# A change to a kernel

A Trainium2 kernel in raw Bass. Each change is traced through the code before it is run; then its result is given, and at the end why.

## The inputs

From the reference program:

~~~python
kernel_name = 'mk_decoder_postln_d1_seqx_r4_21fa3b'
~~~

The reference program's inputs, by name, type and shape:

~~~text
x: float32 [4, 512, 256]
ctx_1024: float32 [4, 1024, 256]
L0_attn_ln_gamma: float32 [256]
L0_attn_ln_beta: float32 [256]
L0_attn_q_gamma: float32 [64]
L0_attn_k_gamma: float32 [64]
L0_attn_w_q: float32 [256, 256]
L0_attn_w_k: float32 [256, 256]
L0_attn_w_v: float32 [256, 256]
L0_attn_w_o: float32 [256, 256]
L0_attn_b_o: float32 [256]
L0_xattn_cos: float32 [1024, 32]
L0_xattn_sin: float32 [1024, 32]
L0_xattn_ln_lat_g: float32 [256]
L0_xattn_ln_lat_b: float32 [256]
L0_xattn_ln_ctx_g: float32 [256]
L0_xattn_ln_ctx_b: float32 [256]
L0_xattn_Wq: float32 [256, 1024]
L0_xattn_Wkv: float32 [256, 2048]
L0_xattn_Wo: float32 [1024, 256]
L0_xattn_bo: float32 [256]
L0_ffn_g1: float32 [256]
L0_ffn_Wq: float32 [256, 256]
L0_ffn_Wdkv: float32 [256, 128]
L0_ffn_Wuk: float32 [128, 256]
L0_ffn_Wuv: float32 [128, 256]
L0_ffn_Wo: float32 [256, 256]
L0_ffn_g2: float32 [256]
L0_ffn_gate_w: float32 [256, 8]
L0_ffn_w1: float32 [8, 256, 512]
L0_ffn_w2: float32 [8, 512, 256]
~~~

## The kernel

This version passes the check below. Parts that the changes do not touch are left out, as marked.

~~~python
from contextlib import ExitStack
import numpy as np
import concourse.bass as bass
from concourse import mybir
ALU = mybir.AluOpType
ACT = mybir.ActivationFunctionType
AX = mybir.AxisListType
F32 = mybir.dt.float32
F32R = mybir.dt.float32r
I32 = mybir.dt.int32
BF16 = mybir.dt.bfloat16
P = 128
B, S, D = 4, 512, 256
KD = D // P
TB = S // P
NT = B * TB
UP = 16
RSQRT_MAGIC = 0x5F3759DF
def as32(ap):
    return ap.bitcast(F32)
class Chain:
    def __init__(self, eng, sem):
        self.eng, self.sem, self.n, self.base = eng, sem, 0, 0
    def start(self, base):
        self.n, self.base = 0, base
    def step(self, ins):
        self.n += 1
        ins.then_inc(self.sem, 1)
        self.eng.wait_ge(self.sem, UP + self.base + self.n)
# ... lines 30 to 37 left out
class Semaphores:
    def __init__(self, nc, ctx, names):
        self.of = {n: ctx.enter_context(nc.semaphore(n)) for n in names}
# ... lines 41 to 43 left out
class Scope:
    def __init__(self, nc, ctx, tag, sems):
        self.nc, self.ctx, self.tag, self.sems = nc, ctx, tag, sems
    def sb(self, name, shape, dt=F32):
        return self.ctx.enter_context(self.nc.sbuf_tensor(f"{self.tag}_{name}", shape, dt))
    def ps(self, name, shape, dt=F32):
        return self.ctx.enter_context(self.nc.psum_tensor(f"{self.tag}_{name}", shape, dt))
    def sem(self, name):
        return self.sems.of[f"{self.tag}_{name}"]
    def dma_sem(self, name):
        return self.ctx.enter_context(self.nc.semaphore(f"{self.tag}_{name}"))
def tile_of(x, t, n=1):
    return x[:, bass.ds(t, n), :]
def flat(ap):
    return ap.rearrange("p a n -> p (a n)")
# ... lines 59 to 61 left out
        last = nc.vector.bn_stats(st[:, i, :], x)
# ... lines 63 to 65 left out
        last = nc.vector.bn_aggr(mv[:, i, :], st[:, i, :])
    ch.step(last)
def layer_norm_stats(nc, ch, tiles, st, mv, rstd, tmp, eps):
    row_stats(nc, ch, tiles, st, mv, tmp)
    ch.step(nc.vector.tensor_scalar_add(mv[:, 0:len(tiles), 1], mv[:, 0:len(tiles), 1], eps))
    newton_rsqrt(nc, ch, rstd[:, 0:len(tiles)], mv[:, 0:len(tiles), 1], tmp[:, 0:len(tiles)], None)
LN_STEPS = 3 + RSQRT_STEPS
class Fills:
    def __init__(self, items, by_act):
        self.items = items
        self.no = {f: n for n, f in enumerate(items)}
        self.act = [sum(map(by_act, items[:n])) for n in range(len(items) + 1)]
        self.dve = [n - a for n, a in enumerate(self.act)]
        self.count = len(items)
        assert self.count % 2 == 0
AH, AD = 4, 64
# ... lines 82 to 89 stand in the diff
        w_lo = sc.sb("w_lo", [P, KD, 3 * D], F32R)
        wo = sc.sb("wo", [P, KD, D])
        g_in = sc.sb("g_in", [P, KD])
        b_in = sc.sb("b_in", [P, KD])
        gam = sc.sb("gam", [P, AG, AD])
        bo = sc.sb("bo", [P, D])
        st = sc.sb("st", [P, NT, 6])
        mv = sc.sb("mv", [P, NT, 2])
        rstd = sc.sb("rstd", [P, NT])
        tmp = sc.sb("tmp", [P, TB * AG])
# ... lines 100 to 107 left out
        v_next = sc.sb("v_next", [P, TB, D])
# ... lines 109 to 115 left out
        w_st = prob[:, 0:3, :].rearrange("p a n -> p (a n)").rearrange("p (k n) -> p k n", k=KD)
        pT = sc.sb("pT", [P, 2, TB, S])
        oT = sc.sb("oT", [P, KD, S])
        p_tp = sc.ps("p_tp", [P, 2, S])
        p_s = sc.ps("p_s", [P, 3, S])
# ... lines 121 to 128 stand in the diff
        qkv_full, qkv_free = sc.sem("qkv_full"), sc.sem("qkv_free")
        stacked = sc.sem("stacked")
        s_full, max_ready, exp_ready, norm_ready = (sc.sem(n) for n in ("s_full", "max_ready", "exp_ready", "norm_ready"))
        av_done, o_free = sc.sem("av_done"), sc.sem("o_free")
        y_full, y_added, v_ready = sc.sem("y_full"), sc.sem("y_added"), sc.sem("v_ready")
        N_ST = 3 * AH
        UN = AH * TB
# ... lines 136 to 141 left out
        first = Fills([f for u in sorted(next_fills) for f in next_fills[u]], by_act)
# ... lines 143 to 150 left out
        def _(sp):
            sp.dma_start(X[:, 0:NT, :], x_dram.rearrange("b (i p) d -> p (b i) d", p=P)).then_inc(x_loaded, 16)
            for n, w in enumerate((wqT, wkT, wvT)):
                sp.dma_start(w_st[:, :, n * D:(n + 1) * D], w.rearrange("(k p) n -> p k n", p=P)).then_inc(loaded, 16)
            sp.dma_start(wo[:, :, :], woT.rearrange("(k p) n -> p k n", p=P)).then_inc(loaded, 16)
            with nc.allow_non_contiguous_dma("small vectors"):
                sp.dma_start(g_in[:, :], ln_g.rearrange("(k p) -> p k", p=P)).then_inc(loaded, 16)
                sp.dma_start(b_in[:, :], ln_b.rearrange("(k p) -> p k", p=P)).then_inc(loaded, 16)
            for h in range(AG):
# ... lines 160 to 172 stand in the diff
                plan, _, act0, dve0 = c
                n = plan.no[f]
                pe.wait_ge(tp_free_act, UP + act0 + plan.act[max(n - 1, 0)])
                pe.wait_ge(tp_free_dve, UP + dve0 + plan.dve[max(n - 1, 0)])
                return p_tp[:, n % 2, :]
            def emptied(c, f):
                plan, _, act0, dve0 = c
                n = plan.no[f]
                pe.wait_ge(tp_free_act, UP + act0 + plan.act[n + 1])
                pe.wait_ge(tp_free_dve, UP + dve0 + plan.dve[n + 1])
# ... lines 183 to 209 left out
            def attention(b, more):
# ... lines 211 to 245 left out
                for i in range(TB):
                    bank = (p_s[:, 2, :], p_o)[i // 2]
                    cols = slice((i % 2) * D, (i % 2 + 1) * D)
                    for k in range(KD):
                        last = nc.tensor.matmul(bank[:, cols], oT[:, k, i * P:(i + 1) * P], wo[:, k, :], start=(k == 0), stop=(k == KD - 1))
# ... lines 251 to 259 stand in the diff
                turn(START, f, 0)
            emptied(START, ("ST", N_ST - 1))
            with pe.Fori(0, B - 1) as b:
                attention(b, True)
            attention(B - 1, False)
        @block.scalar
        def _(act):
            def out_of_bank(c, f, b):
# ... lines 268 to 275 left out
                elif f[0] == "ST":
                    act.wait_ge(s_full, UP + b * UN)
                    ins = nc.scalar.activation(stT[:, f[1], :], bank, ACT.Copy)
                else:
                    act.wait_ge(av_done, UP + b * AH + f[1] - 1)
                    ins = nc.scalar.activation(pT[:, f[1] % 2, f[2], :], bank, ACT.Copy)
                ins.then_inc(tp_free_act, 1)
            def qkv_out(i, b):
                act.wait_ge(qkv_full, UP + b * TB + i + 1)
                if i == 0:
                    act.wait_ge(stacked, UP + b)
                    act.wait_ge(v_ready, UP + b)
                nc.scalar.activation(sq[:, i, :], p_qk[:, :], ACT.Square)
                nc.scalar.activation(qk[:, i, :], p_qk[:, :], ACT.Copy)
                nc.scalar.activation(v_next[:, i, :], p_v[:, 0:D], ACT.Copy).then_inc(qkv_free, 1)
            def attention(b, more):
                c = counts(b, more)
                def pair_out(k):
                    act.wait_ge(av_done, UP + b * AH + 2 * k + 2)
                    act.wait_ge(y_full, UP + b * TB)
                    nc.scalar.activation(oT[:, k, :], p_o[:, :], ACT.Copy).then_inc(o_free, 1)
                for u in range(UN + 3):
                    if u < UN:
                        act.wait_ge(max_ready, UP + b * UN + u + 1)
                        act.wait_ge(av_done, UP + b * AH + u // TB - 2)
# ... lines 301 to 304 left out
                    if more:
                        for f in next_fills.get(u, []):
                            out_of_bank(c, f, b + 1)
                        if QKV_AT <= u < QKV_AT + TB:
                            qkv_out(u - QKV_AT, b + 1)
                    if u - 2 == TURN_AT[1]:
# ... lines 311 to 316 stand in the diff
                qkv_out(i, 0)
            for f in first.items[KD:]:
                out_of_bank(START, f, 0)
            with act.Fori(0, B - 1) as b:
                attention(b, True)
            attention(B - 1, False)
        @block.vector
        def _(dve):
            ch = Chain(dve, dve_steps)
# ... lines 326 to 381 left out
            def add_bias(t0, t1):
                ch.step(nc.vector.tensor_tensor(X[:, t0:t1, :], X[:, t0:t1, :], bo[:, :].unsqueeze(1).broadcast_to([P, t1 - t0, D]), ALU.add))
            def out_stats(t0, t1):
                layer_norm_stats(nc, ch, [X[:, t, :] for t in range(t0, t1)], st, mv, rstd, tmp, 1e-5)
            def out_norm(t0, t1):
                for t in range(t0, t1):
                    last = nc.vector.tensor_scalar(X[:, t, :], X[:, t, :], mv[:, t - t0, 0:1], rstd[:, t - t0:t - t0 + 1], ALU.subtract, ALU.mult)
                ch.step(last)
            def attention(b, more):
                c = counts(b, more)
                DONE = NT - TB
# ... lines 393 to 396 left out
                for u in range(UN + 3):
# ... lines 398 to 425 left out
                    else:
                        if u == 2:
                            add_bias(0, DONE)
                        if u == 4:
                            out_stats(0, DONE)
                        if u == 7:
                            out_norm(0, DONE)
                for i in range(TB):
                    dve.wait_ge(y_full, UP + b * TB + i // 2 * 2 + 2)
                    xi = flat(tile_of(X, b * TB + i))
                    bank = (p_s[:, 2, :], p_o)[i // 2]
# ... lines 437 to 456 stand in the diff
            stack_high()
            stack_low()
# ... lines 459 to 465 stand in the diff
                assert ch.n == loop_steps, (ch.n, loop_steps)
            ch.start(first_steps + (B - 1) * loop_steps)
            attention(B - 1, False)
            add_bias(NT - TB, NT)
            out_stats(NT - TB, NT)
            out_norm(NT - TB, NT)
XH, XD = 16, 64
XP = XH // 2
SC = 1024
CT = SC // P
# ... lines 476 to 492 stand in the diff
        bo = sc.sb("bo", [P, D])
# ... lines 494 to 500 stand in the diff
        rstd = sc.sb("rstd", [P, NL])
        tmp = sc.sb("tmp", [P, NL])
# ... lines 503 to 506 left out
        kv = sc.sb("kv", [P, 2, CT, 2 * P])
        t1 = sc.sb("t1", [P, 4, 2, XD])
        t2 = sc.sb("t2", [P, 4, 2, XD])
        stk = sc.sb("stk", [P, 2, CT, 2, P])
        kT = sc.sb("kT", [P, 2, SC], F32R)
        qT = sc.sb("qT", [P, 2, 2, S], F32R)
        ex = sc.sb("ex", [P, 4, 2, S])
        acc = sc.sb("acc", [P, 2, S])
# ... lines 515 to 528 stand in the diff
        p_bg = sc.ps("p_bg", [P, 2, S])
        m = {n: sc.sem(n) for n in XA_SEMS} | {n: sc.dma_sem(n) for n in XA_DMA_SEMS}
# ... lines 531 to 534 left out
        for p in range(XP):
# ... lines 536 to 545 left out
        NU = XP * PC
        LAST = NU - PC
# ... lines 548 to 555 left out
        no = {f: i for i, f in enumerate(order)}
        act_by = [sum(map(by_act, order[:i + 1])) for i in range(NF)]
        dve_by = [sum(map(by_dve, order[:i + 1])) for i in range(NF)]
        NA, NV = act_by[-1], dve_by[-1]
        assert NF % 2 == 0
# ... lines 561 to 573 stand in the diff
                    sp.dma_start(b_in[:, n, :], bb.rearrange("(k p) -> p k", p=P)).then_inc(m["c_loaded"], 16)
# ... lines 575 to 583 stand in the diff
                    for j in range(2):
                        sp.dma_start(as32(wqd[:, h % 2, :, j * XD:(j + 1) * XD]),
                                     as32(wq[:, :, :, h * XD:(h + 1) * XD].rearrange("p a k n -> p (a k) n"))).then_inc(wqd_loaded[h % 2], 16)
                    if prefetch and h == 2:
                        sp.wait_ge(m["cx_used"], UP + b + 1)
                        sp.dma_start(cx[:, :, :], ctx_dram[bass.ds(b + 1, 1), :, :].rearrange("b (t p) d -> p (b t) d", p=P))\
                            .then_inc(m["cx_loaded"], 16)
# ... lines 591 to 597 stand in the diff
            ROPES = 2 * XP
            with pool.Fori(0, B) as b:
                for r in range(ROPES):
                    p, q = divmod(r, 2)
                    pool.wait_ge(m["rot_ready"], UP + b * ROPES + r + 1)
                    nc.gpsimd.tensor_tensor(t1[:, :, :, 0:32], t1[:, :, :, 0:32], t2[:, :, :, 32:64], ALU.add)
                    nc.gpsimd.tensor_tensor(t1[:, :, :, 32:64], t1[:, :, :, 32:64], t2[:, :, :, 0:32], ALU.add).then_inc(m["kr_ready"], 1)
# ... lines 605 to 607 left out
                    nc.gpsimd.tensor_tensor(stk[:, p % 2, t, :, XD:P], t1[:, :, :, :], stk[:, p % 2, t, :, 0:XD], ALU.subtract)\
                        .then_inc(m["stk_ready"], 1)
        ROPES = 2 * XP
# ... lines 611 to 617 stand in the diff
                pe.wait_ge(m["bg_dve"], UP + b * NV + (dve_by[n - 2] if n >= 2 else dve_by[NF + n - 2] - NV))
                return p_bg[:, n % 2, :]
            def product(out, x, w, halves):
                steps = [(x[i], w[j], k) for i, j in halves for k in range(KD)]
                for n, (xx, ww, k) in enumerate(steps):
# ... lines 623 to 715 left out
            with pe.Fori(0, B - 1) as b:
                batch(b, True)
            batch(B - 1, False)
# ... lines 719 to 726 stand in the diff
                n = no[f]
                act.wait_ge(m["bg_full"], UP + b * NF + n + 1)
                src = p_bg[:, n % 2, :]
                if f[0] == "T":
                    i = f[1]
                    if i < 4:
                        k, t = divmod(4 * i, CT)
# ... lines 734 to 796 left out
            with act.Fori(0, B - 1) as b:
                batch(b, True)
            batch(B - 1, False)
# ... lines 800 to 815 stand in the diff
                    return
                n = no[f]
                dve.wait_ge(m["bg_full"], UP + b * NF + n + 1)
# ... lines 819 to 832 left out
            def rotate(r, b):
# ... lines 834 to 839 left out
                nc.vector.tensor_tensor(t2[:, :, :, :], k4, s2[:, t, :].unsqueeze(2).broadcast_to([P, 4, 2, XD]), ALU.mult)\
                    .then_inc(m["rot_ready"], 1)
            def recip(k, j, b):
                cols = slice(j * (S // 2), (j + 1) * (S // 2))
                dve.wait_ge(m["sum_full"], UP + b * XH + 2 * k + 2)
                dve.wait_ge(m["oT_ready"], UP + b * XP + k)
                nc.vector.reciprocal(rcp[:, cols], p_sum[:, cols]).then_inc(m["sum_used"], 1)
            def divide(k, b):
                dve.wait_ge(m["sum_used"], UP + b * 2 * XP + 2 * k + 2)
                dve.wait_ge(m["o_out"], UP + b * XP + k + 1)
# ... lines 850 to 859 stand in the diff
            def stats_done():
                n = CT + TB
                nc.vector.memset(tmp[:, 0:1], 0.0)
                for i in range(n):
                    last = nc.vector.bn_aggr(mv[:, i, :], st[:, i, :])
                ch.step(last)
                ch.step(nc.vector.tensor_scalar_add(mv[:, 0:n, 1], mv[:, 0:n, 1], 1e-5))
# ... lines 867 to 873 left out
            def split_high(b):
                dve.wait_ge(m["bg_act"], UP + b * NA + act_by[5])
                dve.wait_ge(m["bg_dve"], UP + b * NV + dve_by[5])
                dve.wait_ge(m["bg_full"], UP + b * NF + 6)
                nc.vector.tensor_copy(lT_hi[:, :, :], lT).then_inc(m["cx_used"], 1)
                ch.step(nc.vector.tensor_copy(cT_hi[:, :, :], cT))
            def split_low():
# ... lines 881 to 887 stand in the diff
                        dve.wait_ge(m["exp_ready"], UP + b * NU + u + 1)
                        e = ex[:, u % 4, :, :]
                        nc.vector.tensor_scalar(e, e, LO, HI, ALU.max, ALU.min).then_inc(m["clipped"], 1)
                        dve.wait_ge(m["clipped"], UP + b * NU + u + 1)
                        if c >= 1:
                            base = b * 3 * XH + 3 * h
                            if c == 1:
                                dve.wait_ge(m["esum_ready"], UP + b * XH + h)
                                first = ex[:, (u - 1) % 4, :, :]
                            else:
                                dve.wait_ge(m["added"], UP + base + c - 1)
                                first = acc[:, :, :]
# ... lines 900 to 913 left out
                    if more:
# ... lines 915 to 920 left out
                        if u == LAST + 1:
                            dve.wait_ge(m["bg_full"], UP + (b + 1) * NF)
                            normalise(range(CT, CT + TB), b + 1).then_inc(m["normed"], 1)
                        for f in next_fills.get(u, []):
                            evacuate(f, b + 1)
                        if u == LAST + 4:
# ... lines 927 to 932 stand in the diff
                if more:
                    rotate(0, b + 1)
                    rotate(1, b + 1)
                    for f in first_fills[11:13]:
                        evacuate(f, b + 1)
                for i, x in enumerate(latents(b)):
# ... lines 939 to 971 stand in the diff
LG = LH // 4
MASKED = -1e30
KEPT = TB * (TB + 1) // 2 * P
FIRST = [i * (i + 1) // 2 * P for i in range(TB)]
# ... lines 976 to 982 stand in the diff
def latent_attention(nc, sems, X, ident, x2_dram, g_dram, w_q, w_dkv, w_uk, w_uv, w_o):
    with ExitStack() as ctx:
        sc = Scope(nc, ctx, "la", sems)
        w_hi = sc.sb("w_hi", [P, KD, D + LAT], F32R)
        w_lo = sc.sb("w_lo", [P, KD, D + LAT], F32R)
        u_hi = sc.sb("u_hi", [P, 2 * D], F32R)
        u_lo = sc.sb("u_lo", [P, 2 * D], F32R)
        wo = sc.sb("wo", [P, LG, D])
        g_in = sc.sb("g_in", [P, KD])
        st = sc.sb("st", [P, TB, 6])
        mv = sc.sb("mv", [P, TB, 2])
        rstd = sc.sb("rstd", [P, TB])
        tmp = sc.sb("tmp", [P, TB])
# ... lines 996 to 1000 left out
        ch_ = sc.sb("ch", [P, S], F32R)
# ... lines 1002 to 1015 left out
        w_st = flat(pT0[:, 0, :, :])[:, 0:KD * (D + LAT)].rearrange("p (k n) -> p k n", k=KD)
        u_st = pT0[:, 1, 0, :]
        pT = [pT0[:, :, :, :], big[:, 0:4 * 3 * S].rearrange("p (h t n) -> p h t n", h=4, t=3)]
        oT = sc.sb("oT", [P, LG, S])
# ... lines 1020 to 1024 left out
        m = {n: sc.sem(n) for n in LA_SEMS} | {n: sc.dma_sem(n) for n in LA_DMA_SEMS}
        T2, T3 = KD, KD + 2 * LP
        FILLS = T3 + 3 * LH
        HALF = FILLS // 2
        assert FILLS % 2 == 0
# ... lines 1030 to 1035 stand in the diff
        def _(sp):
            sp.dma_start(w_st[:, :, 0:D], w_q.rearrange("(k p) n -> p k n", p=P)).then_inc(m["loaded"], 16)
            sp.dma_start(w_st[:, :, D:D + LAT], w_dkv.rearrange("(k p) n -> p k n", p=P)).then_inc(m["loaded"], 16)
            sp.dma_start(u_st[:, 0:D], w_uk).then_inc(m["loaded"], 16)
            sp.dma_start(u_st[:, D:2 * D], w_uv).then_inc(m["loaded"], 16)
# ... lines 1041 to 1055 stand in the diff
            pool.wait_ge(m["pool_steps"], UP + 5)
            nc.gpsimd.affine_select(out=mask_b[:, :], in_=mask_b[:, :], compare_op=ALU.is_ge, fill=MASKED, base=0,
                                    pattern=[[-1, P]], channel_multiplier=1).then_inc(m["pool_steps"], 1)
            nc.gpsimd.affine_select(out=ident_b[:, :], in_=ident_b[:, :], compare_op=ALU.not_equal, fill=1.0, base=0,
                                    pattern=[[-1, P]], channel_multiplier=1).then_inc(m["pool_steps"], 1)
            with pool.Fori(0, B) as b:
                for h in range(LH):
                    pool.wait_ge(m["exp_ready"], UP + b * 3 * LH + 3 * h + 3)
                    pool.wait_ge(m["inverted"], UP + b * LH + h + 1)
                    pr = prob[:, h % NB_P, FIRST[TB - 1]:KEPT]
# ... lines 1066 to 1074 stand in the diff
                    return p_tp[:, n % 2, :]
                def emptied(n):
                    pe.wait_ge(m["tp_free_act"], UP + b * HALF + (n + 1) // 2)
                    pe.wait_ge(m["tp_free_dve"], UP + b * HALF + n // 2)
                pe.wait_ge(m["xn_ready"], UP + b + 1)
                for kk in range(KD):
                    bank = fill(kk)
                    for i in range(TB):
# ... lines 1083 to 1088 stand in the diff
                last.then_inc(m["c_full"], 1)
                for i in range(TB):
                    for n, (x, w, kk) in enumerate(steps):
# ... lines 1092 to 1095 left out
                for i in range(TB):
                    if i >= 2:
                        pe.wait_ge(m["qkv_free"], UP + b * (TB + 2) + i + 1)
                    for n, (x, w) in enumerate(((ch_, u_hi), (ch_, u_lo), (cl_, u_hi))):
# ... lines 1100 to 1105 stand in the diff
                    for i in range(TB):
                        last = nc.tensor.transpose(bank[:, i * P:(i + 1) * P], src[:, i, a % LP, :], ident[:, :])
                    last.then_inc(m["tp_full"], 1)
# ... lines 1109 to 1129 left out
                def values(g, j):
# ... lines 1131 to 1138 left out
                    if j == TB - 1:
                        last.then_inc(m["av_done"], 1)
# ... lines 1141 to 1146 left out
                    if s >= LAG + 4:
                        values((s - LAG) // 4 - 1, (s - LAG) % 4)
                for j in range(TB):
# ... lines 1150 to 1155 stand in the diff
                                                start=(g == 0), stop=(g == LG - 1))
# ... lines 1157 to 1163 stand in the diff
                nc.scalar.activation(xT[:, 0, :], p_tp[:, 0, :], ACT.Identity, scale=g_in[:, 0:1]).then_inc(m["tp_free_act"], 1)
                act.wait_ge(m["c_full"], UP + b + 1)
                nc.scalar.activation(cT[:, :], p_o[:, :], ACT.Copy).then_inc(m["o_free"], 1)
                act.wait_ge(m["qkv_full"], UP + b * (TB + 1) + 1)
                for n in range(2):
                    nc.scalar.activation(q[:, n:TB:2, :], p_s[:, n, :].rearrange("p (a d) -> p a d", a=2), ACT.Copy, scale=LD ** -0.5)\
                        .then_inc(m["qkv_free"], 1)
# ... lines 1171 to 1193 left out
                for s in range(LH + LAG):
# ... lines 1195 to 1206 left out
                    if s >= LAG + 8 and (s - LAG) % 4 == 0:
                        g = (s - LAG) // 4 - 2
                        act.wait_ge(m["av_done"], UP + b * LG + g + 1)
                        nc.scalar.activation(oT[:, g, :], p_o[:, :], ACT.Copy).then_inc(m["o_free"], 1)
                for g in range(LG - 2, LG):
                    act.wait_ge(m["av_done"], UP + b * LG + g + 1)
                    nc.scalar.activation(oT[:, g, :], p_o[:, :], ACT.Copy).then_inc(m["o_free"], 1)
# ... lines 1214 to 1227 stand in the diff
                ch.step(nc.vector.scalar_tensor_tensor(mv[:, :, 1], mv[:, :, 1], 1e-6, tmp[:, :], ALU.add, ALU.add))
                newton_rsqrt(nc, ch, rstd[:, :], mv[:, :, 1], tmp[:, :], None)
                for i in range(TB):
                    last = nc.vector.tensor_scalar(xn[:, i, :], xs[i], rstd[:, i:i + 1], None, ALU.mult)
                last.then_inc(m["xn_ready"], 1)
                dve.wait_ge(m["tp_full"], UP + b * FILLS + 2)
                nc.vector.tensor_scalar(xT[:, 1, :], p_tp[:, 1, :], g_in[:, 1:2], None, ALU.mult).then_inc(m["tp_free_dve"], 1)
                dve.wait_ge(m["tp_free_act"], UP + b * HALF + 1)
                dve.wait_ge(m["tp_free_dve"], UP + b * HALF + 1)
                ch.step(nc.vector.tensor_copy(xh[:, :, :], xT[:, :, :]))
                nc.vector.tensor_tensor(xl[:, :, :], xT[:, :, :], as32(xh[:, :, :]), ALU.subtract).then_inc(m["xs_ready"], 1)
# ... lines 1239 to 1285 left out
                        nc.vector.tensor_copy(pT[h // 4 % 2][:, h % 4, n, c0:S], p_tp[:, 1, c0:S]).then_inc(m["tp_free_dve"], 1)
# ... lines 1287 to 1304 left out
NE, EH = 8, 512
EC = EH // P
NB = NT // TB
ME_SEMS = ("dve_steps", "iota_ready", "xn_ready", "tp_full", "tp_free", "ts_ready", "lg_full", "diff_ready",
# ... lines 1309 to 1311 left out
def experts(nc, sems, X, ident, x2_dram, g_dram, gate_w, w1, w2, comb_dram, out):
    with ExitStack() as ctx:
        sc = Scope(nc, ctx, "me", sems)
# ... lines 1315 to 1317 left out
        st = sc.sb("st", [P, NT, 6])
        mv = sc.sb("mv", [P, NT, 2])
        rstd = sc.sb("rstd", [P, NT])
        tmp = sc.sb("tmp", [P, NT])
# ... lines 1322 to 1332 left out
        w_st = sc.sb("w_st", [P, 2, KD * EH])
        w_hi = sc.sb("w_hi", [P, 2, 2, KD * EH], F32R)
        w_lo = sc.sb("w_lo", [P, 2, 2, KD * EH], F32R)
# ... lines 1336 to 1345 left out
        w_loaded = m["w_loaded"]
        cb_loaded = [sc.dma_sem(f"cb_loaded{i}") for i in range(2)]
        NC = NB * EC
# ... lines 1349 to 1445 left out
        def _(dve):
# ... lines 1447 to 1490 left out
            STEPS = 2 + 4 * NC
            with dve.Fori(0, NE // 2) as ep:
# ... lines 1493 to 1498 left out
                    nc.vector.tensor_tensor(w_lo[:, j, :, :], w_st[:, :, :], as32(w_hi[:, j, :, :]), ALU.subtract).then_inc(m["w_split"], 1)
                def add(j, nb):
                    dve.wait_ge(m["y_full"], UP + ep * 2 * NB + j * NB + nb + 1)
                    xb = X[:, nb * TB:(nb + 1) * TB, :]
                    nc.vector.tensor_tensor(xb, p_y[:, nb % 2, :, :].rearrange("p a (c d) -> p (a c) d", d=D), xb, ALU.add).then_inc(m["y_added"], 1)
# ... lines 1504 to 1526 left out
def program(nc, x, w, out, until=9):
    with ExitStack() as ctx:
        X = ctx.enter_context(nc.sbuf_tensor("X", [P, NT, D], F32))
        ident = ctx.enter_context(nc.sbuf_tensor("ident", [P, P], F32))
        id_ready = ctx.enter_context(nc.semaphore("id_ready"))
        stored = ctx.enter_context(nc.semaphore("stored"))
        sems = Semaphores(nc, ctx, [f"{tag}_{n}" for tag, names in (("sa", SA_SEMS), ("xa", XA_SEMS), ("la", LA_SEMS), ("me", ME_SEMS))
                                    for n in names])
        with nc.Block() as block:
            @block.sync
            def _(sp):
                sems.raise_all(sp)
            @block.gpsimd
            def _(pool):
                nc.gpsimd.memset(ident[:, :], 0.0).then_inc(id_ready, 1)
# ... lines 1542 to 1553 stand in the diff
        if until >= 4:
            comb_dram = nc.dram_tensor("comb", [NE, NT * P], F32).ap()
            experts(nc, sems, X, ident, x2_dram, w["L0_ffn_g2"], w["L0_ffn_gate_w"], w["L0_ffn_w1"], w["L0_ffn_w2"], comb_dram, out)
            return
        with nc.Block() as block:
            @block.sync
            def _(sp):
                sp.dma_start(out.rearrange("b (i p) d -> p (b i) d", p=P), X[:, 0:NT, :]).then_inc(stored, 16)
# ... lines 1562 to 1579 left out
~~~

## The check

Each version is built for the chip and then run in the instruction-level simulator with its race detector on. The run must end, and the outputs must be finite and agree with the reference within bounds. A version can fail by a data race, a semaphore race, a deadlock, NaN or inf, wrong values, a read of memory that it has not written, or a refusal by the build. The simulator fills memory that was never written with NaN and refuses most reads of bytes that still belong to an earlier tile.

## Change 1, to the kernel above

~~~diff
--- before.py
+++ after.py
@@ -82,8 +82,8 @@
 AG = 2 * AH
 SA_SEMS = ("split_done", "dve_steps", "xn_ready", "xs_ready", "tp_full", "tp_free_act", "tp_free_dve", "qkv_full",
            "qkv_free", "stacked", "s_full", "max_ready", "exp_ready", "norm_ready", "av_done", "o_free", "y_full",
-           "y_added", "v_ready")
-def self_attention(nc, sems, X, ident, x_dram, ln_g, ln_b, q_g, k_g, wqT, wkT, wvT, woT, b_o):
+           "y_added", "v_ready", "later_split", "w_high")
+def self_attention(nc, sems, X, ident, later, ctx_dram, w_kv, w_q, x_dram, ln_g, ln_b, q_g, k_g, wqT, wkT, wvT, woT, b_o):
     with ExitStack() as ctx:
         sc = Scope(nc, ctx, "sa", sems)
         w_hi = sc.sb("w_hi", [P, KD, 3 * D], F32R)
@@ -121,8 +121,9 @@
         p_qk = sc.ps("p_qk", [P, S])
         p_v = sc.ps("p_v", [P, S])
         p_o = sc.ps("p_o", [P, S])
-        loaded, x_loaded = sc.dma_sem("loaded"), sc.dma_sem("x_loaded")
-        split_done = sc.sem("split_done")
+        loaded, x_loaded, later_loaded = sc.dma_sem("loaded"), sc.dma_sem("x_loaded"), sc.dma_sem("later_loaded")
+        later_split = sc.sem("later_split")
+        w_high, split_done = sc.sem("w_high"), sc.sem("split_done")
         dve_steps = sc.sem("dve_steps")
         xn_ready, xs_ready = sc.sem("xn_ready"), sc.sem("xs_ready")
         tp_full, tp_free_act, tp_free_dve = sc.sem("tp_full"), sc.sem("tp_free_act"), sc.sem("tp_free_dve")
@@ -160,13 +161,35 @@
                 g = q_g if h < AH else k_g
                 sp.dma_start(gam[:, h, :], g.unsqueeze(0).broadcast_to([P, AD])).then_inc(loaded, 16)
             sp.dma_start(bo[:, :], b_o.unsqueeze(0).broadcast_to([P, D])).then_inc(loaded, 16)
+            for n in range(3):
+                if n > 0:
+                    sp.wait_ge(later_split, UP + 2 * n)
+                if n < KD:
+                    for j in range(2):
+                        rows = w_kv[n * P:(n + 1) * P, j * XH * XD:(j + 1) * XH * XD]
+                        sp.dma_start(later.staged.rearrange("p (a n) -> p a n", a=XP)[:, :, j * P:(j + 1) * P],
+                                     rows.rearrange("p (a n) -> p a n", a=XP)).then_inc(later_loaded, 16)
+                else:
+                    sp.dma_start(later.staged.rearrange("p (k n) -> p k n", k=KD), w_q.rearrange("(k p) n -> p k n", p=P)).then_inc(later_loaded, 16)
+            sp.wait_ge(later_split, UP + 6)
+            sp.dma_start(later.cx[:, :, :], ctx_dram[0].rearrange("(t p) d -> p t d", p=P)).then_inc(later_loaded, 16)
+            sp.wait_ge(later_loaded, 32 * KD + 32)
         LOADS = 16 * (7 + AG)
         @block.gpsimd
         def _(pool):
+            pool.wait_ge(w_high, UP + 1)
+            nc.gpsimd.tensor_tensor(w_lo[:, :, :], w_st, as32(w_hi[:, :, :]), ALU.subtract).then_inc(split_done, 1)
             with pool.Fori(0, B) as b:
                 pool.wait_ge(qkv_free, UP + (b + 1) * TB)
                 pool.wait_ge(av_done, UP + b * AH)
                 nc.gpsimd.tensor_copy(v[:, :, :], v_next[:, :, :]).then_inc(v_ready, 1)
+            parts = [(later.wkv_hi[:, k, :, :], later.wkv_lo[:, k, :, :], later.staged.rearrange("p (a n) -> p a n", a=XP)) for k in range(KD)]
+            parts += [(later.wq[:, 0, :, :], later.wq[:, 1, :, :], later.staged.rearrange("p (k n) -> p k n", k=KD))]
+            for n, (high, low, whole) in enumerate(parts):
+                pool.wait_ge(later_loaded, 32 * (n + 1) if n < KD else 32 * KD + 16)
+                nc.gpsimd.tensor_copy(high, whole).then_inc(later_split, 1)
+                pool.wait_ge(later_split, UP + 2 * n + 1)
+                nc.gpsimd.tensor_tensor(low, whole, as32(high), ALU.subtract).then_inc(later_split, 1)
         @block.tensor
         def _(pe):
             def fill(c, f):
@@ -251,9 +274,9 @@
                     last.then_inc(y_full, 1)
                 if more:
                     emptied(c, ("ST", N_ST - 1))
-            pe.wait_ge(split_done, UP + 1)
             for f in first.items[0:KD]:
                 turn(START, f, 0)
+            pe.wait_ge(split_done, UP + 1)
             for i in range(TB):
                 qkv(i, 0)
             for f in first.items[KD:]:
@@ -311,6 +334,7 @@
                         pair_out(0)
                 pair_out(AH // 2 - 1)
             act.wait_ge(loaded, LOADS)
+            nc.scalar.activation(w_hi[:, :, :], w_st, ACT.Copy).then_inc(w_high, 1)
             for f in first.items[0:KD]:
                 out_of_bank(START, f, 0)
             for i in range(TB):
@@ -437,20 +461,18 @@
                     last = nc.vector.tensor_tensor(xi, bank[:, (i % 2) * D:(i % 2 + 1) * D], xi, ALU.add)
                 last.then_inc(y_added, 1)
                 dve.wait_ge(y_added, UP + b + 1)
-            dve.wait_ge(loaded, LOADS)
             dve.wait_ge(x_loaded, 16)
             ch.start(0)
-            ch.step(nc.vector.tensor_copy(w_hi[:, :, :], w_st))
-            ch.step(nc.vector.tensor_scalar(gam[:, 0:AH, :], gam[:, 0:AH, :], AD ** -0.5, None, ALU.mult))
-            nc.vector.tensor_tensor(w_lo[:, :, :], w_st, as32(w_hi[:, :, :]), ALU.subtract).then_inc(split_done, 1)
             layer_norm_stats(nc, ch, [X[:, t, :] for t in range(NT)], st, mv, rstd, tmp, 1e-5)
             BEFORE = ch.n
             normalised(0)
+            dve.wait_ge(loaded, LOADS)
             for f in first.items[0:KD]:
                 out_of_bank(START, f, 0)
             split_rows(START)
             for i in range(TB):
                 square_sums(i, 0)
+            ch.step(nc.vector.tensor_scalar(gam[:, 0:AH, :], gam[:, 0:AH, :], AD ** -0.5, None, ALU.mult))
             rms()
             scale_heads()
             gains()
@@ -459,7 +481,7 @@
             stack_twice()
             for f in first.items[KD:]:
                 out_of_bank(START, f, 0)
-            first_steps, loop_steps = ch.n, ch.n - BEFORE + UN
+            first_steps, loop_steps = ch.n, ch.n - BEFORE - 1 + UN
             with dve.Fori(0, B - 1) as b:
                 ch.start(first_steps + b * loop_steps)
                 attention(b, True)
@@ -476,17 +498,23 @@
 HC = CT // 2
 PC = 2 * HC
 CLIP = 11.0
-XA_SEMS = ("cx_used", "w_split", "dve_steps", "normed", "xs_ready", "bg_full", "bg_act", "bg_dve", "rot_ready",
+XA_SEMS = ("cx_used", "dve_steps", "normed", "xs_ready", "bg_full", "bg_act", "bg_dve", "rot_ready",
            "kr_ready", "khi_ready", "stk_ready", "pool_steps", "s_full", "exp_ready", "clipped", "y_added", "added",
            "esum_ready", "sum_full", "sum_used", "av_done", "o_out", "oT_ready", "y_full")
-XA_DMA_SEMS = ("w_loaded", "c_loaded", "cx_loaded")
-def cross_attention(nc, sems, X, ident, ctx_dram, cos, sin, lat_g, lat_b, ctx_g, ctx_b, w_q, w_kv, w_o, b_o):
+XA_DMA_SEMS = ("c_loaded", "cx_loaded")
+class CrossWeights:
+    def __init__(self, nc, ctx, sems):
+        sc = Scope(nc, ctx, "xw", sems)
+        self.wq = sc.sb("wq", [P, 2, KD, XH * XD], F32R)
+        self.wkv_hi = sc.sb("wkv_hi", [P, KD, XP, 2 * P], F32R)
+        self.wkv_lo = sc.sb("wkv_lo", [P, KD, XP, 2 * P], F32R)
+        self.cx = sc.sb("cx", [P, CT, D])
+        self.staged = flat(self.cx[:, :, :])
+def cross_attention(nc, sems, X, ident, weights, ctx_dram, cos, sin, lat_g, lat_b, ctx_g, ctx_b, w_o, b_o):
     with ExitStack() as ctx:
         sc = Scope(nc, ctx, "xa", sems)
-        wq = sc.sb("wq", [P, 2, KD, XH * XD], F32R)
+        wq, wkv_hi, wkv_lo, cx = weights.wq, weights.wkv_hi, weights.wkv_lo, weights.cx
         wqd = sc.sb("wqd", [P, 2, 2 * KD, P], F32R)
-        wkv_hi = sc.sb("wkv_hi", [P, KD, XP, 2 * P], F32R)
-        wkv_lo = sc.sb("wkv_lo", [P, KD, XP, 2 * P], F32R)
         wo = sc.sb("wo", [P, XP, D])
         g_in = sc.sb("g_in", [P, 2, KD])
         b_in = sc.sb("b_in", [P, 2, KD])
@@ -494,7 +522,6 @@
         c2 = sc.sb("c2", [P, CT, XD])
         s2 = sc.sb("s2", [P, CT, XD])
         ones = sc.sb("ones", [P, XD])
-        cx = sc.sb("cx", [P, CT, D])
         NL = max(CT + TB, NT)
         st = sc.sb("st", [P, NL, 6])
         mv = sc.sb("mv", [P, NL, 2])
@@ -515,14 +542,10 @@
         esum = sc.sb("esum", [P, S])
         rcp = sc.sb("rcp", [P, S])
         oT = sc.sb("oT", [P, XP, S])
-        ex_flat = ex[:, :, :, :].rearrange("p a b n -> p (a b n)")
-        oT_flat = oT[:, :, :].rearrange("p a n -> p (a n)")
         stk_flat = [stk[:, j, :, :, :].rearrange("p t h n -> p (t h n)") for j in range(2)]
         cT = stk_flat[0].rearrange("p (k n) -> p k n", k=KD)
         lT = stk_flat[1][:, 0:KD * S].rearrange("p (k n) -> p k n", k=KD)
         ln = stk_flat[1][:, KD * S:KD * S + TB * D].rearrange("p (i d) -> p i d", d=D)
-        wkv_st = oT_flat.rearrange("p (k a n) -> p k a n", k=KD, a=XP)
-        wq_st = ex_flat[:, 0:KD * XH * XD].rearrange("p (k n) -> p k n", k=KD)
         p_s = sc.ps("p_s", [P, 2, 2, S])
         p_o = sc.ps("p_o", [P, S])
         p_sum = sc.ps("p_sum", [P, S])
@@ -561,13 +584,6 @@
         block = ctx.enter_context(nc.Block())
         @block.sync
         def _(sp):
-            for k in range(KD):
-                rows = w_kv[k * P:(k + 1) * P, :]
-                for j in range(2):
-                    sp.dma_start(wkv_st[:, k, :, j * P:(j + 1) * P],
-                                 rows[:, j * XH * XD:(j + 1) * XH * XD].rearrange("p (a n) -> p a n", a=XP)).then_inc(m["w_loaded"], 16)
-            sp.dma_start(wq_st, w_q.rearrange("(k p) n -> p k n", p=P)).then_inc(m["w_loaded"], 16)
-            sp.dma_start(wo[:, :, :], w_o.rearrange("(k p) n -> p k n", p=P)).then_inc(m["w_loaded"], 16)
             with nc.allow_non_contiguous_dma("small vectors"):
                 for n, (g, bb) in enumerate(((ctx_g, ctx_b), (lat_g, lat_b))):
                     sp.dma_start(g_in[:, n, :], g.rearrange("(k p) -> p k", p=P)).then_inc(m["c_loaded"], 16)
@@ -575,9 +591,8 @@
                 for j in range(2):
                     sp.dma_start(c2[:, :, j * 32:(j + 1) * 32], cos.rearrange("(t p) d -> p t d", p=P)).then_inc(m["c_loaded"], 16)
                     sp.dma_start(s2[:, :, j * 32:(j + 1) * 32], sin.rearrange("(t p) d -> p t d", p=P)).then_inc(m["c_loaded"], 16)
+            sp.dma_start(wo[:, :, :], w_o.rearrange("(k p) n -> p k n", p=P)).then_inc(m["c_loaded"], 16)
             sp.dma_start(bo[:, :], b_o.unsqueeze(0).broadcast_to([P, D])).then_inc(m["c_loaded"], 16)
-            sp.dma_start(cx[:, :, :], ctx_dram[0].rearrange("(t p) d -> p t d", p=P)).then_inc(m["cx_loaded"], 16)
-            sp.wait_ge(m["w_split"], UP + 1)
             def query_weights(b, prefetch):
                 for h in range(XH):
                     sp.wait_ge(m["bg_full"], UP + b * NF + (no[("Q", h - 2)] if h >= 2 else no[("Q", XH + h - 2)] - NF) + 1)
@@ -591,7 +606,7 @@
             with sp.Fori(0, B - 1) as b:
                 query_weights(b, True)
             query_weights(B - 1, False)
-        W_LOADS, C_LOADS = 16 * (2 * KD + 2), 16 * 9
+        C_LOADS = 16 * 10
         @block.gpsimd
         def _(pool):
             nc.gpsimd.memset(ones[:, :], 1.0).then_inc(m["pool_steps"], 1)
@@ -611,7 +626,6 @@
         @block.tensor
         def _(pe):
             pe.wait_ge(m["pool_steps"], UP + 1)
-            pe.wait_ge(m["w_split"], UP + 2)
             def fill(f, b):
                 n = no[f]
                 pe.wait_ge(m["bg_act"], UP + b * NA + (act_by[n - 2] if n >= 2 else act_by[NF + n - 2] - NA))
@@ -719,8 +733,6 @@
         @block.scalar
         def _(act):
             act.wait_ge(m["c_loaded"], C_LOADS)
-            act.wait_ge(m["w_loaded"], W_LOADS)
-            act.wait_ge(m["w_split"], UP + 2)
             def evacuate(f, b):
                 if not by_act(f):
                     return
@@ -800,16 +812,6 @@
         @block.vector
         def _(dve):
             ch = Chain(dve, m["dve_steps"])
-            dve.wait_ge(m["c_loaded"], C_LOADS)
-            dve.wait_ge(m["w_loaded"], W_LOADS)
-            nc.vector.tensor_copy(wq[:, 0, :, :], wq_st)
-            nc.vector.tensor_scalar(s2[:, :, 32:64], s2[:, :, 32:64], -1.0, None, ALU.mult)
-            ch.step(nc.vector.tensor_copy(wkv_hi[:, :, :, :], wkv_st))
-            nc.vector.tensor_tensor(wq[:, 1, :, :], wq_st, as32(wq[:, 0, :, :]), ALU.subtract).then_inc(m["w_split"], 1)
-            for k in range(KD):
-                last = nc.vector.tensor_tensor(wkv_lo[:, k, :, :], wkv_st[:, k, :, :], as32(wkv_hi[:, k, :, :]), ALU.subtract)
-            last.then_inc(m["w_split"], 1)
-            dve.wait_ge(m["w_split"], UP + 2)
             LO, HI = float(np.exp(np.float32(-CLIP))), float(np.exp(np.float32(CLIP)))
             def evacuate(f, b):
                 if not by_dve(f):
@@ -850,10 +852,10 @@
                 nc.vector.tensor_tensor(oT[:, k, :], oT[:, k, :], rcp[:, :], ALU.mult).then_inc(m["oT_ready"], 1)
             def latents(b):
                 return [flat(tile_of(X, b * TB + i)) for i in range(TB)]
-            def stats(n, b):
+            def stats(n, b, first=False):
                 nc.vector.memset(tmp[:, 0:1], 0.0)
-                if n == 0:
-                    dve.wait_ge(m["cx_loaded"], b * 16 + 16)
+                if n == 0 and not first:
+                    dve.wait_ge(m["cx_loaded"], b * 16)
                 for i in range(4 * n, 4 * n + 4):
                     last = nc.vector.bn_stats(st[:, i, :], cx[:, i, :] if i < CT else latents(b)[i - CT])
                 ch.step(last)
@@ -881,7 +883,16 @@
                 nc.vector.tensor_tensor(lT_lo[:, :, :], lT, as32(lT_hi[:, :, :]), ALU.subtract)
                 nc.vector.tensor_tensor(cT_lo[:, :, :], cT, as32(cT_hi[:, :, :]), ALU.subtract).then_inc(m["xs_ready"], 1)
             STEPS = 3 + 2 + RSQRT_STEPS + 1
+            def add_bias(t0, t1):
+                ch.step(nc.vector.tensor_tensor(X[:, t0:t1, :], X[:, t0:t1, :], bo[:, :].unsqueeze(1).broadcast_to([P, t1 - t0, D]), ALU.add))
+            def out_stats(t0, t1):
+                layer_norm_stats(nc, ch, [X[:, t, :] for t in range(t0, t1)], st, mv, rstd, tmp, 1e-5)
+            def out_norm(t0, t1):
+                for t in range(t0, t1):
+                    last = nc.vector.tensor_scalar(X[:, t, :], X[:, t, :], mv[:, t - t0, 0:1], rstd[:, t - t0:t - t0 + 1], ALU.subtract, ALU.mult)
+                ch.step(last)
             def batch(b, more):
+                DONE = NT - TB
                 for u in range(NU + 2):
                     h, c = divmod(u, HC)
                     if u < NU:
@@ -927,6 +938,13 @@
                             split_high(b + 1)
                         if u == LAST + 5:
                             split_low()
+                    else:
+                        if u == LAST + 1:
+                            add_bias(0, DONE)
+                        if u == LAST + 3:
+                            out_stats(0, DONE)
+                        if u == LAST + 5:
+                            out_norm(0, DONE)
                 recip(XP - 1, 0, b)
                 recip(XP - 1, 1, b)
                 divide(XP - 1, b)
@@ -939,33 +957,32 @@
                     dve.wait_ge(m["y_full"], UP + b * TB + i + 1)
                     last = nc.vector.tensor_tensor(x, p_s[:, i // 2, i % 2, 0:D], x, ALU.add)
                 last.then_inc(m["y_added"], 1)
-            ch.start(1)
+                dve.wait_ge(m["y_added"], UP + b + 1)
+            ch.start(0)
             for n in range(3):
-                stats(n, 0)
+                stats(n, 0, first=True)
             stats_done()
             normalise(range(CT + TB), 0).then_inc(m["normed"], 1)
+            dve.wait_ge(m["c_loaded"], C_LOADS)
             for f in first_fills[0:6]:
                 evacuate(f, 0)
             split_high(0)
             split_low()
+            ch.step(nc.vector.tensor_scalar(s2[:, :, 32:64], s2[:, :, 32:64], -1.0, None, ALU.mult))
             rotate(0, 0)
             rotate(1, 0)
             for f in first_fills[10:13]:
                 evacuate(f, 0)
-            assert ch.n == STEPS, (ch.n, STEPS)
+            assert ch.n == STEPS + 1, (ch.n, STEPS)
             with dve.Fori(0, B - 1) as b:
                 ch.start(1 + (b + 1) * STEPS)
                 batch(b, True)
                 assert ch.n == STEPS, (ch.n, STEPS)
+            ch.start(1 + B * STEPS)
             batch(B - 1, False)
-            ch.start(1 + B * STEPS)
-            dve.wait_ge(m["y_added"], UP + B)
-            ch.step(nc.vector.tensor_tensor(X[:, :, :], X[:, :, :], bo[:, :].unsqueeze(1).broadcast_to([P, NT, D]), ALU.add))
-            tiles = [X[:, t, :] for t in range(NT)]
-            layer_norm_stats(nc, ch, tiles, st, mv, rstd, tmp, 1e-5)
-            for t, x in enumerate(tiles):
-                last = nc.vector.tensor_scalar(x, x, mv[:, t, 0:1], rstd[:, t:t + 1], ALU.subtract, ALU.mult)
-            ch.step(last)
+            add_bias(NT - TB, NT)
+            out_stats(NT - TB, NT)
+            out_norm(NT - TB, NT)
 LH, LD = 16, 16
 LAT = 128
 LP = LH // 2
@@ -976,7 +993,7 @@
 NB_P = 4
 LAG = NB_P - 1
 NB_S = 5
-LA_SEMS = ("w_split", "dve_steps", "pool_steps", "xn_ready", "xs_ready", "tp_full", "tp_free_act", "tp_free_dve",
+LA_SEMS = ("w_high", "w_split", "dve_steps", "pool_steps", "xn_ready", "xs_ready", "tp_full", "tp_free_act", "tp_free_dve",
            "c_full", "cs_ready", "qkv_full", "qkv_free", "stacked", "s_full", "max_ready", "exp_ready", "inverted",
            "normed_pool", "normed_dve", "av_done", "o_free", "y_full")
 LA_DMA_SEMS = ("loaded", "x2_stored")
@@ -1030,6 +1047,8 @@
         BANKS = [[(3, 0)], [(2, P), (0, 0)], [(1, 0)]]
         NQ = TB
         assert 3 * (LH - 1) >= NB_S
+        W_LOADS = 16 * 5
+        LOADS = W_LOADS + 16 * 4
         TURN = {0: (0, 0), 1: (1, P), 3: (1, 0), 2: (2, 2 * P)}
         block = ctx.enter_context(nc.Block())
         @block.sync
@@ -1041,15 +1060,18 @@
             with nc.allow_non_contiguous_dma("small vector"):
                 sp.dma_start(g_in[:, :], g_dram.rearrange("(k p) -> p k", p=P)).then_inc(m["loaded"], 16)
             sp.dma_start(x2_dram, X[:, :, :]).then_inc(m["x2_stored"], 16)
-            sp.wait_ge(m["pool_steps"], UP + 2)
+            sp.wait_ge(m["pool_steps"], UP + 1)
+            sp.wait_ge(m["loaded"], W_LOADS)
             rows = w_o.rearrange("(g a p) n -> a p g n", a=4, p=LD)
             for a in range(4):
                 sp.dma_start(wo[32 * a:32 * a + LD, :, :], rows[a]).then_inc(m["loaded"], 16)
-        LOADS = 16 * 9
         @block.gpsimd
         def _(pool):
+            nc.gpsimd.memset(wo[:, :, :], 0.0).then_inc(m["pool_steps"], 1)
+            pool.wait_ge(m["w_high"], UP + 1)
+            nc.gpsimd.tensor_tensor(u_lo[:, :], u_st, as32(u_hi[:, :]), ALU.subtract)
+            nc.gpsimd.tensor_tensor(w_lo[:, :, :], w_st, as32(w_hi[:, :, :]), ALU.subtract).then_inc(m["w_split"], 1)
             nc.gpsimd.memset(v[:, :, :, :], 0.0).then_inc(m["pool_steps"], 1)
-            nc.gpsimd.memset(wo[:, :, :], 0.0).then_inc(m["pool_steps"], 1)
             nc.gpsimd.memset(as32(qT[:, :, :]), 0.0).then_inc(m["pool_steps"], 1)
             nc.gpsimd.memset(mask_b[:, :], 0.0).then_inc(m["pool_steps"], 1)
             nc.gpsimd.memset(ident_b[:, :], 0.0).then_inc(m["pool_steps"], 1)
@@ -1066,9 +1088,6 @@
                     nc.gpsimd.tensor_tensor(pr, pr, ri[:, h, TB - 1:TB].broadcast_to([P, S]), ALU.mult).then_inc(m["normed_pool"], 1)
         @block.tensor
         def _(pe):
-            pe.wait_ge(m["w_split"], UP + 1)
-            pe.wait_ge(m["pool_steps"], UP + 7)
-            pe.wait_ge(m["loaded"], LOADS)
             with pe.Fori(0, B) as b:
                 def fill(n):
                     pe.wait_ge(m["tp_free_dve" if n % 2 else "tp_free_act"], UP + b * HALF + n // 2)
@@ -1083,6 +1102,7 @@
                         last = nc.tensor.transpose(bank[:, i * P:(i + 1) * P], xn[:, i, kk * P:(kk + 1) * P], ident[:, :])
                     last.then_inc(m["tp_full"], 1)
                 pe.wait_ge(m["xs_ready"], UP + b + 1)
+                pe.wait_ge(m["w_split"], UP + 1)
                 steps = [(x, w, kk) for x, w in ((xh, w_hi), (xh, w_lo), (xl, w_hi)) for kk in range(KD)]
                 for n, (x, w, kk) in enumerate(steps):
                     last = nc.tensor.matmul(p_o[:, :], w[:, kk, D:D + LAT], x[:, kk, :], start=(n == 0), stop=(n == len(steps) - 1))
@@ -1100,6 +1120,7 @@
                         last = nc.tensor.matmul(p_s[:, 2 + i % 2, :], x[:, i * P:(i + 1) * P], w[:, :], start=(n == 0), stop=(n == 2))
                     last.then_inc(m["qkv_full"], 1)
                 pe.wait_ge(m["stacked"], UP + b + 1)
+                pe.wait_ge(m["pool_steps"], UP + 7)
                 for a in range(2 * LP):
                     bank = fill(T2 + a)
                     src = kst if a < LP else qst
@@ -1150,6 +1171,7 @@
                     values(LG - 1, j)
                 pe.wait_ge(m["o_free"], UP + (b + 1) * (LG + 1))
                 pe.wait_ge(m["exp_ready"], UP + (b + 1) * 3 * LH)
+                pe.wait_ge(m["loaded"], LOADS)
                 for i in range(TB):
                     for g in range(LG):
                         last = nc.tensor.matmul(p_s[:, i // 2, (i % 2) * D:(i % 2 + 1) * D], oT[:, g, i * P:(i + 1) * P], wo[:, g, :],
@@ -1157,7 +1179,9 @@
                 last.then_inc(m["y_full"], 1)
         @block.scalar
         def _(act):
-            act.wait_ge(m["loaded"], LOADS)
+            act.wait_ge(m["loaded"], W_LOADS)
+            nc.scalar.activation(w_hi[:, :, :], w_st, ACT.Copy)
+            nc.scalar.activation(u_hi[:, :], u_st, ACT.Copy).then_inc(m["w_high"], 1)
             act.wait_ge(m["pool_steps"], UP + 7)
             with act.Fori(0, B) as b:
                 act.wait_ge(m["tp_full"], UP + b * FILLS + 1)
@@ -1214,14 +1238,9 @@
         @block.vector
         def _(dve):
             ch = Chain(dve, m["dve_steps"])
-            dve.wait_ge(m["loaded"], LOADS)
-            nc.vector.tensor_copy(u_hi[:, :], u_st[:, :])
-            ch.step(nc.vector.tensor_copy(w_hi[:, :, :], w_st[:, :, :]))
-            nc.vector.tensor_tensor(u_lo[:, :], u_st[:, :], as32(u_hi[:, :]), ALU.subtract)
-            nc.vector.tensor_tensor(w_lo[:, :, :], w_st[:, :, :], as32(w_hi[:, :, :]), ALU.subtract).then_inc(m["w_split"], 1)
             STEPS = 4 + RSQRT_STEPS + 4
             with dve.Fori(0, B) as b:
-                ch.start(1 + b * STEPS)
+                ch.start(b * STEPS)
                 xs = [flat(tile_of(X, b * TB + i)) for i in range(TB)]
                 row_stats(nc, ch, xs, st, mv, tmp)
                 ch.step(nc.vector.tensor_tensor(tmp[:, :], mv[:, :, 0], mv[:, :, 0], ALU.mult))
@@ -1542,12 +1561,15 @@
                 pool.wait_ge(id_ready, 1)
                 nc.gpsimd.affine_select(out=ident[:, :], in_=ident[:, :], compare_op=ALU.not_equal, fill=1.0, base=0,
                                         pattern=[[-1, P]], channel_multiplier=1).then_inc(id_ready, 1)
-        self_attention(nc, sems, X, ident, x, w["L0_attn_ln_gamma"], w["L0_attn_ln_beta"], w["L0_attn_q_gamma"], w["L0_attn_k_gamma"],
+        shared = ctx.enter_context(ExitStack())
+        weights = CrossWeights(nc, shared, sems)
+        self_attention(nc, sems, X, ident, weights, w["ctx_1024"], w["L0_xattn_Wkv"], w["L0_xattn_Wq"], x, w["L0_attn_ln_gamma"], w["L0_attn_ln_beta"], w["L0_attn_q_gamma"], w["L0_attn_k_gamma"],
                        w["L0_attn_w_q"], w["L0_attn_w_k"], w["L0_attn_w_v"], w["L0_attn_w_o"], w["L0_attn_b_o"])
         if until >= 2:
-            cross_attention(nc, sems, X, ident, w["ctx_1024"], w["L0_xattn_cos"], w["L0_xattn_sin"], w["L0_xattn_ln_lat_g"], w["L0_xattn_ln_lat_b"],
-                            w["L0_xattn_ln_ctx_g"], w["L0_xattn_ln_ctx_b"], w["L0_xattn_Wq"], w["L0_xattn_Wkv"], w["L0_xattn_Wo"],
+            cross_attention(nc, sems, X, ident, weights, w["ctx_1024"], w["L0_xattn_cos"], w["L0_xattn_sin"], w["L0_xattn_ln_lat_g"], w["L0_xattn_ln_lat_b"],
+                            w["L0_xattn_ln_ctx_g"], w["L0_xattn_ln_ctx_b"], w["L0_xattn_Wo"],
                             w["L0_xattn_bo"])
+        shared.close()
         if until >= 3:
             x2_dram = nc.dram_tensor("x2", [P, NT, D], F32).ap()
             latent_attention(nc, sems, X, ident, x2_dram, w["L0_ffn_g1"], w["L0_ffn_Wq"], w["L0_ffn_Wdkv"], w["L0_ffn_Wuk"], w["L0_ffn_Wuv"], w["L0_ffn_Wo"])
~~~

### Trace

1. Hunks in the diff's order.
- `SA_SEMS` gains `later_split` and `w_high`. `self_attention` takes `later`, `ctx_dram`, `w_kv`, `w_q`. New DMA semaphore `later_loaded`.
- SP stages the cross weights through `later.staged`, then loads `later.cx`. Pool makes `w_lo`, and after its loop the later splits.
- PE's `split_done` wait moves below the first `turn`s. ACT writes `w_hi`.
- DVE loses the weight split. Its `loaded` wait moves below `normalised(0)`, and the `gam` scaling moves later. `loop_steps` gets `- 1`.
- `CrossWeights` owns `wq`, `wkv_hi`, `wkv_lo`, `cx`. `w_split` and `w_loaded` leave the cross block, `wo` joins `c_loaded`, and `C_LOADS` becomes 160.
- `stats(first=True)`; `add_bias`, `out_stats`, `out_norm` partly overlap the last batch; chain bases change.
- Latent block: `w_high`, `W_LOADS`; Pool order; PE, ACT and DVE start waits move or vanish.
- `program` builds and closes `shared`.

2. Self-attention weights. ACT waits `loaded, LOADS`, writes `w_hi` and raises `w_high` to UP+1. Pool waits for that, writes `w_lo` from `w_st`, and raises `split_done`. PE waits `split_done` before `qkv(0, 0)`. Could exp overwrite the staging in `prob` while Pool reads it? ACT's exp waits `max_ready`, which comes after scores that PE computes after `split_done`, so Pool has finished.

3. Early reads in that block. The first transposes need `xn` and `ident`; `ident` was built in an earlier block. DVE's `dve.wait_ge(loaded, LOADS)` stands before its first `out_of_bank`, and ACT has its own wait. `gam` is scaled in a `ch.step` before `scale_heads`. The `gam` step now falls after `BEFORE` and is not repeated in the loop, so `- 1` gives the right loop count.

4. Later weights. SP n=0 issues two DMAs, bringing `later_loaded` to 32. Pool copies, waits UP+1, subtracts, and `later_split` is UP+2. SP n=1 waits UP+2 and brings 64; Pool reaches UP+4. SP n=2 waits UP+4 and brings 80, which equals `32 * KD + 16`; Pool reaches UP+6. SP then loads `cx` and waits 96. Every overwrite of `staged` follows both Pool reads. Shapes: `[P, 8, 128]` halves of `[P, 8, 256]`, and `[P, 2, 1024]`, all inside 2048 columns. Pool's operands are SBUF only, so PSUM does not enter.

5. Space. The shared tiles are 16 + 16 + 16 + 8 = 56 KiB per partition, now also live during self-attention. Several of that block's shapes are left out, so a total cannot be formed. The printed large tiles (X 16, `pT` 16, `w_hi` and `w_lo` 6 each, `oT` and `v_next` 4 each) give no sign of overflow. `shared` opens before the block scopes and closes after them, so freeing is last-in first-out.

6. Cross block loads. Four vectors, four cos/sin halves, `wo` and `bo` make 10 DMAs = 160. Does PE read `wo` unordered? It reads it for the output product, after ACT's evacuations, and ACT begins with `act.wait_ge(m["c_loaded"], C_LOADS)`. `cx` for batch 0 was loaded under SP's wait for 96 in the previous block. For batch 1, `stats(0, 1)` waits `cx_loaded` 16, which is the first prefetch. Batch 3 waits 48, the third.

7. Cross chain. DVE starts at 0 and takes STEPS plus one for `s2`, which the assertion checks. The loop starts at 1 + STEPS for b=0, and the tail at 1 + 4·STEPS. `s2` is negated after the `c_loaded` wait and before `rotate(0, 0)`, under a chain step.

8. Overlapped output norm. NU=64, LAST=56, so u=57, 59 and 61 treat tiles 0 to 11. Are those tiles settled? Each batch now ends with `dve.wait_ge(m["y_added"], UP + b + 1)`, so batches 0 to 2 are added. `st`, `mv`, `rstd` hold 16 slots, and stats of a next batch do not run when `more` is false. Tiles 12 to 15 follow the final `y_added` wait.

9. Latent Pool and SP. Pool clears `wo` first (UP+1), then waits `w_high`. ACT raises `w_high` after 80 of `loaded`, before its own `pool_steps` wait, so there is no cycle. SP waits UP+1 and 80 before the four `wo` DMAs, so 80 can only be the first five DMAs. The steps sum to 7. PE's `w_lo` and `u_lo` reads follow `w_split`, and `wo` reads follow the new `loaded, LOADS` wait.

10. `v`, `qT` and masks. PE lost its early `pool_steps` wait. DVE waits `tp_free_act` at UP+1 before `xh`, and ACT raises that only after `pool_steps` UP+7. PE then waits `xs_ready`. Later users are therefore behind the memsets.

11. The removed `dve.wait_ge(m["loaded"], LOADS)` also covered `g_in`. DVE reads it in `nc.vector.tensor_scalar(xT[:, 1, :], p_tp[:, 1, :], g_in[:, 1:2], None, ALU.mult)`. Which wait now orders that read after `sp.dma_start(g_in[:, :], ...)`, the fifth DMA?
- DVE's preceding wait is `tp_full` at UP+2.
- PE raises `tp_full` after `xn_ready` UP+1, which DVE raises itself from X.
- At b=0, `fill(0)` waits `tp_free_act` at UP+0 and `fill(1)` waits `tp_free_dve` at UP+0. Both hold from the start.
- PE's start waits on `w_split`, `pool_steps` and `loaded` are removed. `w_split` is now waited after `xs_ready`, and `loaded` before the last product.

12. Does ACT close it? ACT waits 80, but DVE's wait on `tp_free_act` stands in the line after the `g_in` read. `tp_full` depends on PE alone. `row_stats` and the chain wait only on `dve_steps`. Neither PE nor DVE waits on anything derived from `loaded` before this read. The Trainium skill's DMA page says the completion semaphore's full count is what shows the data has landed; nothing carries that count to DVE here.

13. Forecast. The DMA write of `g_in` and DVE's first-trip read of `g_in[:, 1:2]` are unordered. Whether the bytes have landed by then depends on timing, but the missing order exists on every schedule, so the race detector should report a data race. The earlier blocks show no fault in the printed lines; the unformed space total is the remaining doubt.

Verdict before the run: it fails with a data race (chance of passing: 7 in 100).

### Result

The version failed with a data race.

~~~text
RaceCondition: Single-core race (core 0)
READ(la_g_in) without proper synchronization with prior op WRITE(la_g_in) that updates la_loaded to 80, but this READ only waited on la_loaded >= 0. The prior op is SDMA packets on HWDGE queue of SP (qSPDynamicHW) engines 0,1,2,3,4,5,6,7,8,9,10,11,12,13,14,15 (#167 on engine 0).
Prior Instruction I-9589 :  SP DMACopy out=[dt.float32@la_g_in_set:[[2, 128], [1, 2], [1, 1]]] in=[dt.float32@in_L0_ffn_g1_set:[[1, 128], [128, 2], [1, 1]]] queue=qSPDynamicHW mode=Copy oob_is_err=True cce_op=AluOpType.bypass single_packet=False ant_dge_precooked=True  update:S[la_loaded]+=16
Current Instruction I-11282 : DVE TensorScalarPtr wait:S[la_tp_full]>=R[DVE_tmp_11279] out=[dt.float32@la_xT_set+512:[[1024, 128], [1, 512]]] in=[dt.float32@la_p_tp_set+512:[[1024, 128], [1, 512]], dt.float32@la_g_in_set+1:[[2, 128], [1, 1]]] op0=AluOpType.mult reverse0=False op1=AluOpType.bypass reverse1=False apply_transpose=False is_tensor_scalar_addr=False is_scalar_tensor_tensor=False is_tensor_tensor_scan=False negate_second_output=False  update:S[la_tp_free_dve]++1
~~~

## Trying a fix

Steps 11 and 12 found this: `la_g_in` is `g_in`, 80 is `W_LOADS`, after the fifth DMA. DVE's printed wait is only on `la_tp_full`. The repair must give DVE that count before its read; just before it, `row_stats` and normalisation stay free of the loads.

~~~diff
--- before.py
+++ after.py
@@ -1251,4 +1251,5 @@
                 last.then_inc(m["xn_ready"], 1)
                 dve.wait_ge(m["tp_full"], UP + b * FILLS + 2)
+                dve.wait_ge(m["loaded"], W_LOADS)
                 nc.vector.tensor_scalar(xT[:, 1, :], p_tp[:, 1, :], g_in[:, 1:2], None, ALU.mult).then_inc(m["tp_free_dve"], 1)
                 dve.wait_ge(m["tp_free_act"], UP + b * HALF + 1)
~~~

SP holds the four `wo` DMAs until `loaded` reaches 80, so DVE's wait counts exactly the first five, and the later increments are ordered after those. On later trips it is already met. The five DMAs need nothing from DVE, so no cycle forms, and no tile or chain count changes. The run built and reached this block, so space is settled; the remaining risk is a second fault later in the latent block or in the experts, or wrong values. Chance of passing: 90 in 100.

The patched version passed the check.

The run confirms that the missing count was the only fault that the check sees; the patched version was not run on a chip. The patch cures the fault. On the first trip DVE's statistics and normalisation, and the PE transposes that fill `p_tp`, stay free of the loads, and no part of the change is given up. The wait repeats on later trips, where it is already met.

## Why change 1 failed

The deciding rule is on the Trainium skill's DMA page: only the full semaphore count shows that the data has landed. In the kernel before the change, DVE began the latent block with `dve.wait_ge(m["loaded"], LOADS)`, 16 × 9 = 144, which covered the load of `g_in`. The change removed it together with the weight split. A chip could therefore read stale `g_in`; that was not run.

The trace in hindsight. The forecast before the first run was right. Steps 11 and 12 decided it, and both hold: they asked which wait orders the read, and did not let a wait in the line after it count.

Step 5 rested on left-out shapes, and the build has since settled its doubt. Step 6 placed PE's `wo` read after ACT's evacuations through lines that are left out. The patched version passed the whole check with those parts unchanged, so the check finds no fault there.

To carry over. When a block of work moves to another engine and its DMA wait goes with it, list every buffer that wait covered. Then find, for each later reader or writer on the old engine or on an engine that was ordered behind it, a wait or a barrier before the access that follows the load's full count, either directly or through another engine's semaphore.
